# A change to a kernel

A Trainium2 kernel in raw Bass. Each change is traced through the code before it is run; then its result is given, and at the end why.

## The inputs

From the reference program:

~~~python
kernel_name = 'mk_conv_preact_d1_conv_nchw96_1ca507'
_drawn_inputs = setup_inputs
def setup_inputs(seed: int = 0):
    np.random.seed(seed)
    _w = jnp.asarray
    def _rec_inputs():
        import jax
        import jax.numpy as jnp
        _gk = jax.random.key(seed)
        x = -0.0001476 + 0.9999 * jax.random.normal(jax.random.fold_in(_gk, 1), (8, 96, 224, 224), jnp.float32)
        return x
    x = _rec_inputs()
    def _L0_conv_setup():
        import jax, jax.numpy as jnp
        import numpy as np
        WT_LEVELS = 3
        def haar2d(x):
            a = x[:, :, 0::2, 0::2]
            b = x[:, :, 0::2, 1::2]
            c = x[:, :, 1::2, 0::2]
            d = x[:, :, 1::2, 1::2]
            ll = (a + b + c + d) * 0.5
            lh = (a - b + c - d) * 0.5
            hl = (a + b - c - d) * 0.5
            hh = (a - b - c + d) * 0.5
            return jnp.stack([ll, lh, hl, hh], axis=2)
        def ihaar2d(co):
            ll, lh, hl, hh = (co[:, :, 0], co[:, :, 1], co[:, :, 2], co[:, :, 3])
            a = (ll + lh + hl + hh) * 0.5
            b = (ll - lh + hl - hh) * 0.5
            c = (ll + lh - hl - hh) * 0.5
            d = (ll - lh - hl + hh) * 0.5
            B, C, h, w = ll.shape
            top = jnp.stack([a, b], axis=-1).reshape(B, C, h, 2 * w)
            bot = jnp.stack([c, d], axis=-1).reshape(B, C, h, 2 * w)
            return jnp.stack([top, bot], axis=3).reshape(B, C, 2 * h, 2 * w)
        def dwconv(x, w):
            return jax.lax.conv_general_dilated(x, w, (1, 1), 'SAME', dimension_numbers=('NCHW', 'OIHW', 'NCHW'), feature_group_count=x.shape[1])
        key = jax.random.key(seed)
        ks = jax.random.split(key, 5)
        B, C, H, W, K, L = (8, 96, 224, 224, 5, WT_LEVELS)
        x = jax.random.normal(ks[0], (B, C, H, W), jnp.float32)
        base_w = jax.random.normal(ks[1], (C, 1, K, K), jnp.float32) * 0.1
        base_b = jax.random.normal(ks[2], (C,), jnp.float32) * 0.01
        base_scale = jnp.ones((1, C, 1, 1), jnp.float32)
        wconv_w = jax.random.normal(ks[3], (L, 4 * C, 1, K, K), jnp.float32) * 0.1
        wscale = jnp.full((L, 1, 4 * C, 1, 1), 0.1, jnp.float32)
        return {'x': x, 'base_w': base_w, 'base_b': base_b, 'base_scale': base_scale, 'wconv_w': wconv_w, 'wscale': wscale}
    _L0_conv_all = _L0_conv_setup()
    _L0_conv_in = {k: v for k, v in _L0_conv_all.items() if k in ('base_w', 'base_b', 'base_scale', 'wconv_w', 'wscale', )}
    del _L0_conv_all
    return {
        "x": x,
        "L0_conv_base_w": _L0_conv_in["base_w"],
        "L0_conv_base_b": _L0_conv_in["base_b"],
        "L0_conv_base_scale": _L0_conv_in["base_scale"],
        "L0_conv_wconv_w": _L0_conv_in["wconv_w"],
        "L0_conv_wscale": _L0_conv_in["wscale"],
    }
def setup_inputs(seed=0):
    import zlib
    import numpy as np
    out = dict(_drawn_inputs(seed))
    spreads = {'L0_conv_base_scale': (1.0, 0.2), 'L0_conv_wscale': (0.10000000149011612, 0.6)}
    factors = {'L0_conv_base_b': 6.488}
    for name, (base, spread) in spreads.items():
        noise = np.random.default_rng([zlib.crc32(name.encode()), seed]).standard_normal(out[name].shape)
        drawn = base * np.exp(spread * noise) if base else spread * noise
        out[name] = jnp.asarray(drawn.astype(out[name].dtype))
    for name, factor in factors.items():
        out[name] = (out[name] * factor).astype(out[name].dtype)
    return out
~~~

## The kernel

This version passes the check below. Parts that the changes do not touch are left out, as marked.

~~~python
from contextlib import ExitStack
import concourse.bass as bass
from concourse import mybir
def build(nc, x, base_w, base_b, base_scale, wconv_w, wscale, ident_c, avg_c, haar0_c, haar1_c, out):
    f32 = mybir.dt.float32
    f16 = mybir.dt.float16
    ALU = mybir.AluOpType
    ACT = mybir.ActivationFunctionType
    B, C, H, W = x.shape
    GC = 3
    R = 16
    RB = H // R
    P = RB * B
    NJ = W // 16
    NG = NJ // 2
    KS, PATCH = 5, 10
    LV = 3
    S_X, S_W = 4.0, 256.0
    SLOTS = 6
    FREE = R * W
    PIECE = 448
    MCOL, SHIFT = 144, B
    HC = W // 2
    QC = W // 4
    HB = HC // 2
    EPS = 1e-5
    PX = PATCH * 2 * 24
    EDGE = 2 * 48
    FIRST, PIECES = 16, 4
    STRIP = 8
    STRIPS = 32 // STRIP
    PXE = PX + EDGE
    BLOCKS = [(0, 3), (3, 6), (6, 9), (9, 12), (12, NJ)]
    REACH = [(max(16 * j0 - 4, 0), min(16 * j1 + 4, W)) for j0, j1 in BLOCKS]
    UNITS = len(BLOCKS)
    MEAN_AT, VAR_AT = 508, 510
    PARTS = 4
    PART = FREE // PARTS
    TWN = 8
    ctx = ExitStack()
    with ctx:
        def sb(name, shape, dt=f32):
            return ctx.enter_context(nc.sbuf_tensor(name, shape, dt))
        def sem(name):
            return ctx.enter_context(nc.semaphore(name))
        X = sb("X", [128, SLOTS, FREE])
        XN = sb("XN", [128, FREE])
        XHL = sb("XHL", [128, 2, 2, 4 * NG, MCOL], f16)
        XH, XL = XHL[:, 0, :, :, :], XHL[:, 1, :, :, :]
# ... lines 50 to 56 left out
        N1 = sb("N1", [128, 8 * HC])
        N2 = sb("N2", [128, 4 * QC])
        ident = sb("ident", [P, P])
        avg = sb("avg", [P, P])
# ... lines 61 to 64 left out
        bias = sb("bias", [128, C])
        ST = sb("ST", [128, GC * 8, 6])
        MV = sb("MV", [128, 2])
        GM = sb("GM", [128, 1])
        SQ = sb("SQ", [128, 8])
        RG = sb("RG", [128, 1])
        NB = sb("NB", [128, 1])
        ZP = sb("ZP", [C, LV, 4 * PATCH, 2, 38], f16)
        EC = sb("EC", [C, 32 * PXE + EDGE], f16)
        O2 = [ctx.enter_context(nc.psum_tensor(f"O{p}", [128, 2, 512], f32)) for p in range(2)]
        O = [[O2[p][:, b, :] for b in range(2)] for p in range(2)]
        S = [ctx.enter_context(nc.psum_tensor(f"S{p}", [128, 512], f32)) for p in range(2)]
        A2 = ctx.enter_context(nc.psum_tensor("A", [128, 2, 512], f32))
        A = [A2[:, b, :] for b in range(2)]
        off = [0]
        def carve(n):
            off[0] += n
            return XN[0:C, off[0] - n:off[0]]
        WCf, AAf, HHf = carve(LV * 4 * 25), carve(LV * 4 * 25), carve(LV * 4 * 25)
        BWf, WSf, BSf, ZZf = carve(25), carve(LV * 4), carve(1), carve(LV * 4 * PATCH * PATCH)
        EA = XHL[0:C, :, :, :, :].rearrange("p a b n m -> p (a b n m)")[:, 0:32 * PX]
        EB = X[0:C, 3:6, :].rearrange("p s n -> p (s n)").bitcast(f16)[:, 0:32 * PXE + EDGE]
        PLACE = (EA, EB, EC)
        ENTRY = (PX, PXE, PXE)
        TABLE = (32 * PX, 32 * PXE + EDGE, 32 * PXE + EDGE)
        table = [nc.dram_tensor(f"table{lv}", [C, TABLE[lv]], f16, kind="Internal") for lv in range(LV)]
# ... lines 91 to 111 left out
        h1_low = sem("h1_low")
        h2_full = sem("h2_full")
        h2_high = sem("h2_high")
        h2_low = sem("h2_low")
        top_done = sem("top_done")
        bottom_done = sem("bottom_done")
        top1_done = sem("top1_done")
        bottom1_done = sem("bottom1_done")
        o_done = sem("o_done")
        fin = sem("fin")
        last_added = sem("last_added")
        l2_done = sem("l2_done")
        n2_evac = sem("n2_evac")
        l1_done = sem("l1_done")
        n1_evac = sem("n1_evac")
        n1_ready = sem("n1_ready")
        xadd_done = sem("xadd_done")
        mv_ready = sem("mv_ready")
        vq_ready = sem("vq_ready")
        gn_first = sem("gn_first")
        var_ready = sem("var_ready")
        root_done = sem("root_done")
        stat_step = sem("stat_step")
        gn_ready = sem("gn_ready")
        block = ctx.enter_context(nc.Block())
        def at(per, ch, const=0):
            return per * ch + const
        def wait(eng, s, value):
            if value > 0:
                eng.wait_ge(s, value)
        def past_end(ch):
            return ch >= C
        def group_of(ch):
            return ch // GC
        def bank_view(bank, rows, cols):
            return bank[:, 0:rows * cols].rearrange("p (r w) -> p r w", r=rows)
        def pair(ch, v):
            return (UNITS * ch + v) % 2
        S_OF = {"h1a": 0, "h1b": 1, "h2": 0, "t0": 1, "t1": 0, "t2": 1, "t3": 0, "t4": 1, "t5": 0, "t6": 1}
        def s_bank(g):
            return S[S_OF[f"t{g}"]]
        def spread_places(lv, tile, entries=range(32)):
            for entry in entries:
                rp, c = (entry // 16, entry % 16) if lv == 0 else (entry // 8 % 2, 8 * (entry // 16) + entry % 8)
                c2, q = c // 2, 2 * rp + c % 2
                src = ZP[:, lv, PATCH * q:PATCH * q + PATCH, :, 14 - 2 * c2:38 - 2 * c2]
                place = entry * ENTRY[lv] + (EDGE if lv else 0)
                yield tile[:, place:place + PX].rearrange("p (n a b) -> p n a b", a=2, b=24), src
        def strip_leaving(ch):
            if 1 <= ch <= STRIPS:
                yield 2, ch - 1
            if STRIPS <= ch < 2 * STRIPS:
                yield 1, ch - STRIPS
            if 2 * STRIPS <= ch < 3 * STRIPS:
                yield 0, ch - 2 * STRIPS
        def strip_spread(ch):
            n = ch - STRIPS + 1
            return (1 - n // STRIPS, n % STRIPS) if 0 <= n < 2 * STRIPS else None
        def strip_entries(k):
            return range(STRIP * k, STRIP * k + STRIP)
        @block.sync
        def _(sp):
            def plane(t, place, q):
                return bass.AP(t.tensor, place + q * PART, [[FREE, RB], [C * H * W, B], [1, PART]])
            def x_place(ch):
                return ch * (H * W)
            def load_part(ch, q, place):
                s = ch % SLOTS
                wait(sp, stored[q], (ch - SLOTS + 1) * 16)
                sp.dma_start(X[0:P, s, q * PART:(q + 1) * PART], plane(x, place, q)).then_inc(x_in[s][q], 16)
            def store_part(ch, q, place):
                s = ch % SLOTS
                if ch == C - 1 and q > 0:
                    sp.wait_ge(last_added, q)
                else:
                    wait(sp, xadd_done, at(PARTS, ch, q + 1))
                sp.dma_start(plane(out, place, q), X[0:P, s, q * PART:(q + 1) * PART]).then_inc(stored[q], 16)
            def load_tw0(ch):
                b = ch % 2
                wait(sp, o_done, at(UNITS, ch, -UNITS))
                for r2 in range(4):
                    src = bass.AP(table[0], ch * TABLE[0], [[PX, 32], [1, PX]])
                    sp.dma_start(TW0[32 * r2:32 * r2 + 32, b, 2 * r2 * 48:2 * r2 * 48 + PX], src).then_inc(tw_in[b], 16)
            def half_tile(ch, tile, lv, half, row):
                b, n = ch % 2, PX + EDGE
                src = bass.AP(table[lv], ch * TABLE[lv], [[PXE, 32], [EDGE, 2], [1, n]])
                sp.dma_start(tile[64 * half:64 * half + 64, b, row * 48:row * 48 + n], src).then_inc(tw_in[b], 16)
            def load_tw1(ch):
                wait(sp, l1_done, at(2, ch, -2))
                for half in range(2):
                    half_tile(ch, TW1, 1, half, 4 * half)
            def load_tw2(ch):
                wait(sp, l2_done, at(1, ch, -1))
                for half in range(2):
                    half_tile(ch, TW2, 2, half, 0)
            sp.dma_start(WCf.rearrange("c (l n) -> c l n", l=LV),
                         wconv_w.rearrange("l (c s) a b -> c l (s a b)", s=4)).then_inc(weights_in, 16)
            sp.dma_start(BWf, base_w.rearrange("c a b -> c (a b)")).then_inc(weights_in, 16)
            sp.dma_start(WSf.rearrange("c (l n) -> c l n", l=LV),
                         wscale.rearrange("l (c s) -> c l s", s=4)).then_inc(weights_in, 16)
            sp.dma_start(BSf, base_scale.rearrange("(c o) -> c o", o=1)).then_inc(weights_in, 16)
            sp.dma_start(ident[:, :], ident_c).then_inc(consts_in, 16)
            sp.dma_start(avg[:, :], avg_c).then_inc(consts_in, 16)
            sp.dma_start(haar0f[:, :], haar0_c).then_inc(consts_in, 16)
            sp.dma_start(haar1f[:, :], haar1_c).then_inc(consts_in, 16)
            sp.dma_start(bias[:, :], base_b.partition_broadcast(128)).then_inc(consts_in, 16)
            for ch in range(GC):
                for q in range(PARTS):
                    load_part(ch, q, x_place(ch))
            for lv in range(LV):
                sp.wait_ge(spread[lv], 1)
                n = TABLE[lv] // PIECES
                sp.dma_start(table[lv].ap()[0:FIRST, :].rearrange("c (k n) -> c k n", n=n),
                             PLACE[lv][0:FIRST, 0:TABLE[lv]].rearrange("c (k n) -> c k n", n=n)).then_inc(table_first[lv], 16)
            sp.wait_ge(pads_clear, 4)
            for lv in range(LV):
                sp.wait_ge(table_first[lv], 16)
            load_tw0(0)
            load_tw1(0)
# ... lines 231 to 234 left out
            def store_strip(lv, k):
                if lv < 2:
                    sp.wait_ge(strip_ready, (1 - lv) * STRIPS + k + 1)
                n0, n1 = STRIP * k * ENTRY[lv], STRIP * (k + 1) * ENTRY[lv]
                if lv > 0 and k == STRIPS - 1:
                    n1 += EDGE
                sp.dma_start(table[lv].ap()[FIRST:C, n0:n1], EC[FIRST:C, n0:n1]).then_inc(strip_out[k], 16)
            for ch in range(C):
                if ch + 1 == FIRST:
                    for k in range(STRIPS):
                        sp.wait_ge(strip_out[k], LV * 16)
                more = not past_end(ch + 1)
                store = ch > 0
                load = store and not past_end(ch + 5)
                out_place = x_place(ch - 1) if store else 0
                in_place = x_place(ch + 5) if load else 0
                for q in range(PARTS + 1):
                    for turn, load_level in enumerate((load_tw0, load_tw2, load_tw1)):
# ... lines 253 to 262 left out
            for q in range(PARTS):
                sp.wait_ge(stored[q], C * 16)
        def n1_pairs(q0, q1, a):
            rows = q1 - q0
            v = N1[0:P, q0 * 2 * HC:q1 * 2 * HC].rearrange("p (r two c d) -> p r two c d", two=2, c=QC, d=2)
            n = N2[0:P, q0 * QC:q1 * QC].rearrange("p (r c o) -> p r c o", r=rows, o=1).to_broadcast([P, rows, QC, 2])
            return v[:, :, a, :, :], n
        def x_pairs(ch, q, a):
            v = X[0:P, ch % SLOTS, q * PART:(q + 1) * PART].rearrange("p (r two c d) -> p r two c d", two=2, c=HC, d=2)
            n = N1[0:P, q * 2 * HC:(q + 1) * 2 * HC].rearrange("p (r c o) -> p r c o", r=2, o=1).to_broadcast([P, 2, HC, 2])
            return v[:, :, a, :, :], n
        @block.gpsimd
        def _(pool):
            def n1_add(ch, parts):
                wait(pool, n1_evac, at(1, ch, 1))
                for a in range(2):
                    v, n = n1_pairs(0, parts, a)
                    op = nc.gpsimd.tensor_tensor(v, v, n, ALU.add)
                op.then_inc(n1_ready, 1)
            def x_add(ch, parts):
                wait(pool, n1_ready, at(1, ch, 1))
                wait(pool, fin, at(UNITS, ch, UNITS))
                for q in range(parts):
                    for a in range(2):
                        v, n = x_pairs(ch, q, a)
                        op = nc.gpsimd.tensor_tensor(v, v, n, ALU.add)
                    op.then_inc(xadd_done, 1)
            pool.wait_ge(table_first[0], 16)
            for b in range(2):
                for t in (XH, XL):
                    for m0, m1 in ((0, SHIFT), (SHIFT + P, MCOL)):
                        nc.gpsimd.memset(t[:, b, :, m0:m1], 0.0).then_inc(columns_clear, 1)
            for ch in range(C - 1):
                n1_add(ch, PARTS)
                x_add(ch, PARTS)
            n1_add(C - 1, 1)
            x_add(C - 1, 1)
        @block.scalar
        def _(act):
            nc.scalar.memzero(ZP[:, :, :, :, :]).then_inc(pads_clear, 1)
            def clear_edges(t):
                nc.scalar.memzero(t[:, 0:32 * PXE].rearrange("c (e n) -> c e n", n=PXE)[:, :, 0:EDGE]).then_inc(edges_clear, 1)
                nc.scalar.memzero(t[:, 32 * PXE:32 * PXE + EDGE]).then_inc(edges_clear, 1)
# ... lines 306 to 308 left out
            clear_edges(EC)
            act.wait_ge(consts_in, 80)
            nc.scalar.activation(haar0[:, :], haar0f[:, :], ACT.Copy).then_inc(haar_done, 1)
            nc.scalar.activation(haar1[:, :], haar1f[:, :], ACT.Copy).then_inc(haar_done, 1)
            act.wait_ge(patch_done, 1)
            act.wait_ge(edges_clear, 4)
            for dst, src in spread_places(2, EC):
                op = nc.scalar.activation(dst, src, ACT.Copy)
            op.then_inc(spread[2], 1)
            for t in (XH1, XL1, XH2, XL2):
                nc.scalar.memzero(t[:, :, :]).then_inc(pads_clear, 1)
            def high_t(ch, g):
                wait(act, t_full, at(NG, ch, g + 1))
                src = s_bank(g)[:, 0:4 * P].rearrange("p (j m) -> p j m", m=P)
                nc.scalar.activation(XH[:, ch % 2, 4 * g:4 * g + 4, SHIFT:SHIFT + P], src, ACT.Copy).then_inc(t_high, 1)
            def high_1(ch, h):
                n = 4 if h == 0 else NG - 4
                wait(act, h1_full, at(2, ch, h + 1))
                src = S[h][:, 0:n * P].rearrange("p (j m) -> p j m", m=P)
                nc.scalar.activation(XH1[:, 4 * h:4 * h + n, SHIFT:SHIFT + P], src, ACT.Copy).then_inc(h1_high, 1)
            def high_2(ch):
                wait(act, h2_full, at(1, ch, 1))
                src = S[0][:, 0:2 * P].rearrange("p (j m) -> p j m", m=P)
                nc.scalar.activation(XH2[:, :, SHIFT:SHIFT + P], src, ACT.Copy).then_inc(h2_high, 1)
            NORM = [(0, 4), (4, 8), (8, NJ)]
            NORM_GROUPS = (2, 4, NG)
            def normalise(ch, n):
                wait(act, gn_ready, group_of(ch) + 1)
                wait(act, t_full, at(NG, ch - 1, NORM_GROUPS[n]))
                j0, j1 = NORM[n]
                src = X[0:P, ch % SLOTS, :].rearrange("p (r j c) -> p j r c", r=R, c=16)[:, j0:j1, :, :]
                dst = XN[0:P, j0 * 256:j1 * 256].rearrange("p (j r c) -> p j r c", r=R, c=16)
                nc.scalar.activation(dst, src, ACT.Identity, scale=RG[0:P, 0:1], bias=NB[0:P, 0:1]).then_inc(norm_done, 1)
            def n2_out(ch):
                wait(act, l2_done, at(1, ch, 1))
                wait(act, n1_ready, at(1, ch))
                src = A2[0:P, :, 0:4 * 28].rearrange("p b (r c) -> p b r c", r=4)
                dst = N2[0:P, :].rearrange("p (r b c) -> p b r c", r=4, b=2)
                nc.scalar.activation(dst, src, ACT.Identity, scale=0.25 / (S_X * S_W),
                                     bias=bias[0:P, ch:ch + 1]).then_inc(n2_evac, 1)
            def n1_out(ch):
                wait(act, l1_done, at(2, ch, 2))
                wait(act, xadd_done, at(PARTS, ch))
                src = A2[0:P, :, 0:8 * HB].rearrange("p b (r c) -> p b r c", r=8)
                dst = N1[0:P, :].rearrange("p (r b c) -> p b r c", r=8, b=2)
                nc.scalar.activation(dst, src, ACT.Copy, scale=0.5 / (S_X * S_W)).then_inc(n1_evac, 1)
            def root(group):
                wait(act, var_ready, group + 1)
                nc.scalar.activation(SQ[0:P, 1:2], SQ[0:P, 0:1], ACT.Sqrt).then_inc(root_done, 1)
            def spread_strip(lv, k, n0, n1):
                for gone in range(k + 1) if lv == 0 else (k,):
                    act.wait_ge(strip_out[gone], (2 - lv) * 16)
                for dst, src in spread_places(lv, EC, strip_entries(k)[n0:n1]):
                    op = nc.scalar.activation(dst, src, ACT.Copy)
                return op
            root(0)
            normalise(0, 0)
            act.wait_ge(pads_clear, 8)
            act.wait_ge(columns_clear, 4)
            for g in (0, 1):
                high_t(0, g)
# ... lines 370 to 373 left out
            for g in (4, 5, 6):
                high_t(0, g)
            act.wait_ge(columns_clear, 8)
            for ch in range(C):
                more = not past_end(ch + 1)
# ... lines 379 to 407 left out
        def _(dve):
            links = [0]
            def link(op):
                links[0] += 1
                op.then_inc(chain, 1)
                dve.wait_ge(chain, links[0])
            dve.wait_ge(weights_in, 64)
            WC = WCf.rearrange("c (ls n) -> c ls n", n=25)
            link(nc.vector.tensor_tensor(WC, WC, WSf.rearrange("c (ls o) -> c ls o", o=1)
# ... lines 417 to 425 left out
            HV = HHf.rearrange("c (l x a b) -> c l x a b", l=LV, x=4, a=KS)
            Z = ZZf.rearrange("c (l q a b) -> c l q a b", l=LV, q=4, a=PATCH)
# ... lines 428 to 432 left out
            BW = BWf.rearrange("c (a b) -> c a b", a=KS)
# ... lines 434 to 437 left out
            link(op)
            dve.wait_ge(pads_clear, 1)
            ZR = ZZf.rearrange("c (l n b) -> c l n b", l=LV, b=PATCH)
            for lv in range(LV):
# ... lines 442 to 446 left out
            op.then_inc(patch_done, 1)
            dve.wait_ge(patch_done, 1)
            def spread_table(lv):
                for dst, src in spread_places(lv, PLACE[lv]):
                    op = nc.vector.tensor_copy(dst, src)
                op.then_inc(spread[lv], 1)
            def chan_stats(ch, c0, c1):
                for c in range(c0, c1):
                    dve.wait_ge(x_in[ch % SLOTS][c * PIECE // PART], (ch // SLOTS + 1) * 16)
                    op = nc.vector.bn_stats(ST[0:P, 8 * (ch % GC) + c, :], X[0:P, ch % SLOTS, c * PIECE:(c + 1) * PIECE])
                return op
            STEPS = 9
            def step(op, group, n):
                op.then_inc(stat_step, 1)
                dve.wait_ge(stat_step, group * STEPS + n)
            def stats_mean(op, group):
                step(op, group, 1)
                nc.vector.memset(SQ[0:P, 7:8], 0.0)
                nc.vector.bn_aggr(MV[0:P, :], ST[0:P, :, :].rearrange("p a b -> p (a b)")).then_inc(mv_ready, 1)
            def take_mean(group):
                return nc.vector.tensor_copy(GM[0:P, :], S[1][0:P, MEAN_AT:MEAN_AT + 1])
            def stats_var(op, group):
                step(op, group, 2)
                step(nc.vector.tensor_tensor(SQ[0:P, 2:3], MV[0:P, 0:1], GM[0:P, :], ALU.subtract), group, 3)
                nc.vector.scalar_tensor_tensor(SQ[0:P, 3:4], SQ[0:P, 2:3], SQ[0:P, 2:3], MV[0:P, 1:2], ALU.mult,
                                               ALU.add).then_inc(vq_ready, 1)
            def take_var(group):
                return nc.vector.tensor_scalar(SQ[0:P, 0:1], S[1][0:P, VAR_AT:VAR_AT + 1], EPS, None, ALU.add)
            def stats_scale(ch, group):
                wait(dve, root_done, group + 1)
                step(nc.vector.reciprocal(SQ[0:P, 4:5], SQ[0:P, 1:2]), group, 4)
                step(nc.vector.tensor_tensor(SQ[0:P, 5:6], SQ[0:P, 4:5], SQ[0:P, 4:5], ALU.mult), group, 5)
                step(nc.vector.tensor_tensor(SQ[0:P, 5:6], SQ[0:P, 5:6], SQ[0:P, 0:1], ALU.mult), group, 6)
                step(nc.vector.tensor_scalar(SQ[0:P, 5:6], SQ[0:P, 5:6], -0.5 * S_X, 1.5 * S_X, ALU.mult, ALU.add), group, 7)
                wait(dve, norm_done, at(3, ch))
                step(nc.vector.tensor_tensor(RG[0:P, :], SQ[0:P, 4:5], SQ[0:P, 5:6], ALU.mult), group, 8)
                step(nc.vector.scalar_tensor_tensor(NB[0:P, :], GM[0:P, :], -1.0, RG[0:P, :], ALU.mult, ALU.mult), group, 9)
                nc.vector.memset(SQ[0:P, 6:7], 0.0).then_inc(gn_ready, 1)
            def low_t(ch, g):
                wait(dve, t_high, at(NG, ch, g + 1))
                src = s_bank(g)[:, 0:4 * P].rearrange("p (j m) -> p j m", m=P)
                return nc.vector.tensor_tensor(XL[:, ch % 2, 4 * g:4 * g + 4, SHIFT:SHIFT + P], src,
                                               XH[:, ch % 2, 4 * g:4 * g + 4, SHIFT:SHIFT + P], ALU.subtract)
            def low_1(ch, h):
                n = 4 if h == 0 else NG - 4
                wait(dve, h1_high, at(2, ch, h + 1))
                src = S[h][:, 0:n * P].rearrange("p (j m) -> p j m", m=P)
                nc.vector.tensor_tensor(XL1[:, 4 * h:4 * h + n, SHIFT:SHIFT + P], src,
                                        XH1[:, 4 * h:4 * h + n, SHIFT:SHIFT + P], ALU.subtract).then_inc(h1_low, 1)
            def low_2(ch):
                wait(dve, h2_high, at(1, ch, 1))
                src = S[0][:, 0:2 * P].rearrange("p (j m) -> p j m", m=P)
                nc.vector.tensor_tensor(XL2[:, :, SHIFT:SHIFT + P], src, XH2[:, :, SHIFT:SHIFT + P],
                                        ALU.subtract).then_inc(h2_low, 1)
            def final(ch, v):
                wait(dve, o_done, at(UNITS, ch, v + 1))
                wait(dve, fin, at(UNITS, ch, v))
                e0, e1 = REACH[v]
                t = X[0:P, ch % SLOTS, :].rearrange("p (b r w) -> p b r w", b=2, r=8)[:, :, :, e0:e1]
                o = O2[pair(ch, v)][0:P, :, 0:8 * (e1 - e0)].rearrange("p b (r w) -> p b r w", r=8)
                nc.vector.scalar_tensor_tensor(t, o, 1.0 / (S_X * S_W), t, ALU.mult, ALU.add).then_inc(fin, 1)
            spread_table(0)
            dve.wait_ge(edges_clear, 2)
            spread_table(1)
            for ch in range(GC):
                op = chan_stats(ch, 0, 8)
            stats_mean(op, 0)
            dve.wait_ge(gn_first, 1)
            stats_var(take_mean(0), 0)
            dve.wait_ge(gn_first, 2)
            take_var(0).then_inc(var_ready, 1)
            stats_scale(0, 0)
            for g in range(NG):
                low_t(0, g).then_inc(t_low, 1)
            for ch in range(C):
# ... lines 522 to 541 left out
                if stats:
                    last = chan_stats(ch + 4, 7, 8)
                if ch == 0:
                    chan_stats(4, 0, 4)
                if more:
                    for g in (2, 3):
                        low_t(ch + 1, g).then_inc(t_low, 1)
                if ch == 0:
                    chan_stats(4, 4, 8)
                if fresh:
                    stats_mean(last, group_of(ch) + 1)
                final(ch, 3)
                if more:
                    op = low_t(ch + 1, 4)
                    if fresh:
                        op = take_mean(group_of(ch) + 1)
                        op.then_inc(t_low, 1)
                        wait(dve, t_low, at(NG, ch + 1, 5))
                        op = nc.vector.memset(SQ[0:P, 7:8], 0.0)
                        stats_var(op, group_of(ch) + 1)
                    else:
                        op.then_inc(t_low, 1)
                    low_t(ch + 1, 5).then_inc(t_low, 1)
                final(ch, 4)
                if more:
                    op = low_t(ch + 1, 6)
                    if fresh:
                        take_var(group_of(ch) + 1).then_inc(var_ready, 1)
                        op = nc.vector.memset(SQ[0:P, 7:8], 0.0)
                    op.then_inc(t_low, 1)
                    if fresh:
                        stats_scale(ch + 2, group_of(ch) + 1)
            wait(dve, n1_evac, at(1, C - 1, 1))
            for a in range(2):
                v, n = n1_pairs(1, PARTS, a)
                op = nc.vector.tensor_tensor(v, v, n, ALU.add)
            link(op)
            wait(dve, fin, at(UNITS, C - 1, UNITS))
            for q in range(1, PARTS):
                for a in range(2):
                    v, n = x_pairs(C - 1, q, a)
                    op = nc.vector.tensor_tensor(v, v, n, ALU.add)
                op.then_inc(last_added, 1)
        @block.tensor
        def _(pe):
            def average(group, var):
                pe.wait_ge(vq_ready if var else mv_ready, group + 1)
                src, place = (SQ[0:P, 3:4], VAR_AT) if var else (MV[0:P, 0:1], MEAN_AT)
                return nc.tensor.matmul(S[1][0:P, place:place + 1], avg[:, :], src, start=True, stop=True)
            def free_for_t(ch, g):
                if g == 0:
                    return h1_low, at(2, ch - 1, 2)
                if g == 1:
                    return h2_low, at(1, ch - 1, 1)
                return t_low, at(NG, ch, g - 1)
            def transposes(ch, g, averaged=None):
                wait(pe, norm_done, at(3, ch, (1, 1, 2, 2, 3, 3, 3)[g]))
                s, value = free_for_t(ch, g)
                wait(pe, s, value)
                bank = s_bank(g)
                for n in range(4):
                    j = 2 * g + n % 2
                    at_n = (2 * j + n // 2) * 128
                    op = nc.tensor.transpose(bank[:, n * P:(n + 1) * P], XN[0:P, at_n:at_n + 128], ident[:, :])
                if averaged is not None:
                    op = average(averaged, g == 6)
                op.then_inc(t_full, 1)
            def add(bank, lhs, rhs, begun):
                op = nc.tensor.matmul(bank, lhs, rhs, start=not begun[0], stop=True, skip_group_check=True)
                begun[0] = True
                return op
            def haar_1(ch):
                wait(pe, t_low, at(NG, ch, NG))
                for h in range(2):
                    n = 4 if h == 0 else NG - 4
                    for part, t in enumerate((XH, XL)):
                        for c in range(4):
                            src = t[:, ch % 2, 16 * h + c:16 * h + 4 * n:4, SHIFT:SHIFT + P]
                            dst = S[h][32 * c:32 * c + 32, 0:n * P].rearrange("p (j m) -> p j m", m=P)
                            op = nc.tensor.matmul(dst, haar0[:, :], src, start=part == 0, stop=part == 1,
                                                  skip_group_check=True)
                    op.then_inc(h1_full, 1)
            def haar_2(ch):
                wait(pe, h1_low, at(2, ch, 2))
                for part, t in enumerate((XH1, XL1)):
                    for c in range(4):
                        g = 4 * (c // 2) + c % 2
                        src = t[:, g:g + 3:2, SHIFT:SHIFT + P]
                        dst = S[0][32 * c:32 * c + 32, 0:2 * P].rearrange("p (j m) -> p j m", m=P)
                        op = nc.tensor.matmul(dst, haar1[:, :], src, start=part == 0, stop=part == 1,
                                              skip_group_check=True)
                op.then_inc(h2_full, 1)
            PRODUCTS = ((0, 0), (0, 1), (1, 0))
            TOP, BOTTOM, ALL = slice(0, 64), slice(64, 128), slice(0, 128)
            def weights(tile, ch, rows, r0, r1, part, c0, c1):
                return tile[rows, ch % 2, :].rearrange("p (r a c) -> p r a c", a=2, c=24)[:, r0:r1, part, c0:c1]
            def columns(v):
                e0, e1 = REACH[v]
                for j in range(*BLOCKS[v]):
                    a0, a1 = max(16 * j - 4, e0), min(16 * j + 20, e1)
                    yield j, a0 - e0, a1 - e0, a0 - (16 * j - 4), a1 - (16 * j - 4)
            def own(ch, v, begun):
                width = REACH[v][1] - REACH[v][0]
                for j, a0, a1, w0, w1 in columns(v):
                    for part, wp in PRODUCTS:
                        for s in range(2):
                            n = 4 * (j // 2) + 2 * s + j % 2
                            lhs = (XL if part else XH)[:, ch % 2, n, SHIFT:SHIFT + 128]
                            dst = bank_view(O[pair(ch, v)][s], 8, width)[:, :, a0:a1]
                            op = add(dst, lhs, weights(TW0, ch, ALL, 4, 12, wp, w0, w1), begun[s])
                return op
            def outer(ch, v, begun):
                width = REACH[v][1] - REACH[v][0]
                for j, a0, a1, w0, w1 in columns(v):
                    for part, wp in PRODUCTS:
                        t = XL if part else XH
                        n = 4 * (j // 2) + j % 2
                        top = add(bank_view(O[pair(ch, v)][1], 8, width)[:, 4:8, a0:a1], t[TOP, ch % 2, n, 2 * SHIFT:2 * SHIFT + 128],
                            weights(TW0, ch, TOP, 0, 4, wp, w0, w1), begun[1])
                        bottom = add(bank_view(O[pair(ch, v)][0], 8, width)[:, 0:4, a0:a1], t[BOTTOM, ch % 2, n + 2, 0:128],
                                     weights(TW0, ch, BOTTOM, 12, 16, wp, w0, w1), begun[0])
                top.then_inc(top_done, 1)
                bottom.then_inc(bottom_done, 1)
            def inner(ch, v, begun):
                wait(pe, top_done, at(6, ch, v + 1))
                wait(pe, bottom_done, at(6, ch, v + 1))
                width = REACH[v][1] - REACH[v][0]
                for j, a0, a1, w0, w1 in columns(v):
                    for part, wp in PRODUCTS:
                        t = XL if part else XH
                        n = 4 * (j // 2) + j % 2
                        add(bank_view(O[pair(ch, v)][1], 8, width)[:, 0:4, a0:a1], t[BOTTOM, ch % 2, n, SHIFT:SHIFT + 128],
                            weights(TW0, ch, BOTTOM, 12, 16, wp, w0, w1), begun[1])
                        op = add(bank_view(O[pair(ch, v)][0], 8, width)[:, 4:8, a0:a1],
                                 t[TOP, ch % 2, n + 2, SHIFT:SHIFT + 128],
                                 weights(TW0, ch, TOP, 0, 4, wp, w0, w1), begun[0])
                return op
            def columns_1(g, b):
                a0, a1 = max(16 * g - 4, HB * b), min(16 * g + 20, HB * b + HB)
                return a0 - HB * b, a1 - HB * b, a0 - (16 * g - 4), a1 - (16 * g - 4)
            def own_1(ch, groups, begun):
                for g in groups:
                    for part, wp in PRODUCTS:
                        lhs = (XL1 if part else XH1)[:, g, SHIFT:SHIFT + 128]
                        for b in range(2):
                            a0, a1, w0, w1 = columns_1(g, b)
                            if a0 < a1:
                                op = add(bank_view(A[b], 8, HB)[:, :, a0:a1], lhs,
                                         weights(TW1, ch, ALL, 4, 12, wp, w0, w1), begun[b])
                return op
            def outer_1(ch, b):
                for g in range(4):
                    g_top, g_bottom = (g, 3 + g) if b == 0 else (3 + g, g)
                    a0, a1, w0, w1 = columns_1(g_top, b)
                    c0, c1, x0, x1 = columns_1(g_bottom, 1 - b)
                    for part, wp in PRODUCTS:
                        t = XL1 if part else XH1
                        top = add(bank_view(A[b], 8, HB)[:, 4:8, a0:a1], t[TOP, g_top, 2 * SHIFT:2 * SHIFT + 128],
                                  weights(TW1, ch, TOP, 0, 4, wp, w0, w1), [True])
                        bottom = add(bank_view(A[1 - b], 8, HB)[:, 0:4, c0:c1], t[BOTTOM, g_bottom, 0:128],
                                     weights(TW1, ch, BOTTOM, 12, 16, wp, x0, x1), [True])
                return top, bottom
            def outer_1_first(ch):
                top, bottom = outer_1(ch, 0)
                top.then_inc(top1_done, 1)
                bottom.then_inc(bottom1_done, 1)
            def outer_1_second(ch):
                wait(pe, top1_done, at(1, ch, 1))
                wait(pe, bottom1_done, at(1, ch, 1))
                for op in outer_1(ch, 1):
                    op.then_inc(l1_done, 1)
            def level_2(ch, n, rows, bank, c0, begun):
                a0, a1 = max(c0 - 4, 28 * bank), min(c0 + 20, 28 * bank + 28)
                for row in range(3):
                    for part, wp in PRODUCTS:
                        lhs = (XL2 if part else XH2)[rows, n, (2 - row) * SHIFT:(2 - row) * SHIFT + 128]
                        yield add(bank_view(A[bank], 4, 28)[:, :, a0 - 28 * bank:a1 - 28 * bank], lhs,
                                  weights(TW2, ch, rows, 4 * row, 4 * row + 4, wp, a0 - c0 + 4, a1 - c0 + 4), begun[bank])
            def side_by_side(one, other):
                for pair in zip(one, other):
                    pass
                return pair
            def period(ch):
                more = not past_end(ch + 1)
                fresh = ch % GC == 1 and not past_end(ch + 2)
                begun = [[[False], [False]] for _ in range(UNITS)]
                pe.wait_ge(tw_in[ch % 2], (ch // 2 + 1) * (16 * TWN))
                if ch == 0:
                    pe.wait_ge(t_low, NG)
                wait(pe, fin, at(UNITS, ch, -1))
                outer(ch, 0, begun[0])
                if ch > 0:
# ... lines 734 to 738 left out
                own(ch, 0, begun[0]).then_inc(o_done, 1)
                wait(pe, fin, at(UNITS, ch, 0))
                own(ch, 1, begun[1])
                haar_2(ch)
                outer(ch, 1, begun[1])
                wait(pe, fin, at(UNITS, ch, 1))
                outer(ch, 2, begun[2])
                inner(ch, 1, begun[1]).then_inc(o_done, 1)
                inner(ch, 2, begun[2])
                own(ch, 2, begun[2]).then_inc(o_done, 1)
                if more:
                    transposes(ch + 1, 0)
                    transposes(ch + 1, 1)
                wait(pe, fin, at(UNITS, ch, 2))
                own(ch, 3, begun[3])
                if more:
                    transposes(ch + 1, 2)
                    transposes(ch + 1, 3)
                outer(ch, 3, begun[3])
                begun2 = [[False], [False]]
                wait(pe, h2_low, at(1, ch, 1))
                wait(pe, n1_evac, at(1, ch))
                side_by_side(level_2(ch, 0, TOP, 0, 0, begun2), level_2(ch, 0, BOTTOM, 1, 32, begun2))
                inner(ch, 3, begun[3]).then_inc(o_done, 1)
                wait(pe, fin, at(UNITS, ch, 3))
                outer(ch, 4, begun[4])
                top, bottom = side_by_side(level_2(ch, 1, TOP, 0, 16, begun2), level_2(ch, 1, BOTTOM, 1, 48, begun2))
                top.then_inc(top_done, 1)
                bottom.then_inc(bottom_done, 1)
                inner(ch, 4, begun[4])
                wait(pe, bottom_done, at(6, ch, 6))
                for op in level_2(ch, 1, TOP, 1, 16, begun2):
                    pass
                op.then_inc(l2_done, 1)
                if more:
                    transposes(ch + 1, 4, group_of(ch) + 1 if fresh else None)
                    transposes(ch + 1, 5)
                own(ch, 4, begun[4]).then_inc(o_done, 1)
                begun1 = [[False], [False]]
                wait(pe, n2_evac, at(1, ch, 1))
                own_1(ch, range(4), begun1)
                if more:
                    transposes(ch + 1, 6, group_of(ch) + 1 if fresh else None)
                own_1(ch, range(4, NG), begun1)
            pe.wait_ge(consts_in, 80)
            pe.wait_ge(haar_done, 2)
            average(0, False).then_inc(gn_first, 1)
            average(0, True).then_inc(gn_first, 1)
# ... lines 787 to 792 left out
def kernel(x, L0_conv_base_w, L0_conv_base_b, L0_conv_base_scale, L0_conv_wconv_w, L0_conv_wscale):
# ... lines 794 to 797 left out
    B, C, H, W = x.shape
    L = L0_conv_wconv_w.shape[0]
    RB = H // 16
# ... lines 801 to 821 left out
    args = [nc.dram_tensor(f"in_{n}", a.shape, f, kind="ExternalInput").ap() for n, a in arrays.items()]
    out = nc.dram_tensor("out", (B, C, H, W), f, kind="ExternalOutput").ap()
# ... lines 824 to 826 left out
~~~

## The check

Each version is built for the chip and then run in the instruction-level simulator with its race detector on. The run must end, and the outputs must be finite and agree with the reference within bounds. A version can fail by a data race, a semaphore race, a deadlock, NaN or inf, wrong values, a read of memory that it has not written, or a refusal by the build. The simulator fills memory that was never written with NaN and refuses most reads of bytes that still belong to an earlier tile. The race detector takes semaphore waits and drains, with what follows from them, as order. Queue order serves between TensorE's matmuls and transposes, except in the row-tile case below; on another engine it does not order a compute instruction's write after an earlier compute instruction's read, whatever the distance. It also counts as data races, when nothing orders them, two engines on one PSUM bank and 32-partition quadrant, reads included; two matmuls from different row tiles of one tiling mode into one bank and quadrant; and two Pool instructions in which different Q7 cores both read or both write the same 16 partitions, the cores being counted from each operand's start partition. A wait on an engine's compute instruction covers its earlier compute instructions. Most reads of SBUF or PSUM bytes last written under another tensor's name are refused, padding included.

## Change 1, to the kernel above

~~~diff
--- before.py
+++ after.py
@@ -22,6 +22,7 @@
     MCOL, SHIFT = 144, B
     HC = W // 2
     QC = W // 4
+    REACH_2 = QC // 2 + 8
     HB = HC // 2
     EPS = 1e-5
     PX = PATCH * 2 * 24
@@ -121,6 +122,7 @@
         fin = sem("fin")
         last_added = sem("last_added")
         l2_done = sem("l2_done")
+        n2_half = sem("n2_half")
         n2_evac = sem("n2_evac")
         l1_done = sem("l1_done")
         n1_evac = sem("n1_evac")
@@ -201,7 +203,7 @@
                 for half in range(2):
                     half_tile(ch, TW1, 1, half, 4 * half)
             def load_tw2(ch):
-                wait(sp, l2_done, at(1, ch, -1))
+                wait(sp, l2_done, at(2, ch, -2))
                 for half in range(2):
                     half_tile(ch, TW2, 2, half, 0)
             sp.dma_start(WCf.rearrange("c (l n) -> c l n", l=LV),
@@ -275,6 +277,7 @@
         def _(pool):
             def n1_add(ch, parts):
                 wait(pool, n1_evac, at(1, ch, 1))
+                wait(pool, n2_evac, at(1, ch, 1))
                 for a in range(2):
                     v, n = n1_pairs(0, parts, a)
                     op = nc.gpsimd.tensor_tensor(v, v, n, ALU.add)
@@ -340,12 +343,12 @@
                 dst = XN[0:P, j0 * 256:j1 * 256].rearrange("p (j r c) -> p j r c", r=R, c=16)
                 nc.scalar.activation(dst, src, ACT.Identity, scale=RG[0:P, 0:1], bias=NB[0:P, 0:1]).then_inc(norm_done, 1)
             def n2_out(ch):
-                wait(act, l2_done, at(1, ch, 1))
+                wait(act, l2_done, at(2, ch, 2))
                 wait(act, n1_ready, at(1, ch))
-                src = A2[0:P, :, 0:4 * 28].rearrange("p b (r c) -> p b r c", r=4)
+                src = A2[0:P, :, 0:4 * REACH_2].rearrange("p b (r c) -> p b r c", r=4)[:, :, :, 0:QC // 2]
                 dst = N2[0:P, :].rearrange("p (r b c) -> p b r c", r=4, b=2)
                 nc.scalar.activation(dst, src, ACT.Identity, scale=0.25 / (S_X * S_W),
-                                     bias=bias[0:P, ch:ch + 1]).then_inc(n2_evac, 1)
+                                     bias=bias[0:P, ch:ch + 1]).then_inc(n2_half, 1)
             def n1_out(ch):
                 wait(act, l1_done, at(2, ch, 2))
                 wait(act, xadd_done, at(PARTS, ch))
@@ -505,6 +508,12 @@
                 t = X[0:P, ch % SLOTS, :].rearrange("p (b r w) -> p b r w", b=2, r=8)[:, :, :, e0:e1]
                 o = O2[pair(ch, v)][0:P, :, 0:8 * (e1 - e0)].rearrange("p b (r w) -> p b r w", r=8)
                 nc.vector.scalar_tensor_tensor(t, o, 1.0 / (S_X * S_W), t, ALU.mult, ALU.add).then_inc(fin, 1)
+            def n2_add(ch):
+                wait(dve, l2_done, at(2, ch, 2))
+                wait(dve, n2_half, at(1, ch, 1))
+                n = N2[0:P, :].rearrange("p (r c) -> p r c", r=4)[:, :, QC // 2:REACH_2]
+                a = A[0][0:P, 0:4 * REACH_2].rearrange("p (r c) -> p r c", r=4)[:, :, QC // 2:REACH_2]
+                nc.vector.scalar_tensor_tensor(n, a, 0.25 / (S_X * S_W), n, ALU.mult, ALU.add).then_inc(n2_evac, 1)
             spread_table(0)
             dve.wait_ge(edges_clear, 2)
             spread_table(1)
@@ -551,6 +560,7 @@
                 if fresh:
                     stats_mean(last, group_of(ch) + 1)
                 final(ch, 3)
+                n2_add(ch)
                 if more:
                     op = low_t(ch + 1, 4)
                     if fresh:
@@ -572,6 +582,7 @@
                     if fresh:
                         stats_scale(ch + 2, group_of(ch) + 1)
             wait(dve, n1_evac, at(1, C - 1, 1))
+            wait(dve, n2_evac, at(1, C - 1, 1))
             for a in range(2):
                 v, n = n1_pairs(1, PARTS, a)
                 op = nc.vector.tensor_tensor(v, v, n, ALU.add)
@@ -663,8 +674,8 @@
                 top.then_inc(top_done, 1)
                 bottom.then_inc(bottom_done, 1)
             def inner(ch, v, begun):
-                wait(pe, top_done, at(6, ch, v + 1))
-                wait(pe, bottom_done, at(6, ch, v + 1))
+                wait(pe, top_done, at(UNITS, ch, v + 1))
+                wait(pe, bottom_done, at(UNITS, ch, v + 1))
                 width = REACH[v][1] - REACH[v][0]
                 for j, a0, a1, w0, w1 in columns(v):
                     for part, wp in PRODUCTS:
@@ -710,12 +721,13 @@
                 wait(pe, bottom1_done, at(1, ch, 1))
                 for op in outer_1(ch, 1):
                     op.then_inc(l1_done, 1)
-            def level_2(ch, n, rows, bank, c0, begun):
-                a0, a1 = max(c0 - 4, 28 * bank), min(c0 + 20, 28 * bank + 28)
+            def level_2(ch, n, rows, begun):
+                bank, c0, e0 = (0, 16 * n, 0) if rows == TOP else (1, 32 + 16 * n, QC // 2)
+                a0, a1 = max(c0 - 4, 0), min(c0 + 20, QC)
                 for row in range(3):
                     for part, wp in PRODUCTS:
                         lhs = (XL2 if part else XH2)[rows, n, (2 - row) * SHIFT:(2 - row) * SHIFT + 128]
-                        yield add(bank_view(A[bank], 4, 28)[:, :, a0 - 28 * bank:a1 - 28 * bank], lhs,
+                        yield add(bank_view(A[bank], 4, REACH_2)[:, :, a0 - e0:a1 - e0], lhs,
                                   weights(TW2, ch, rows, 4 * row, 4 * row + 4, wp, a0 - c0 + 4, a1 - c0 + 4), begun[bank])
             def side_by_side(one, other):
                 for pair in zip(one, other):
@@ -758,18 +770,13 @@
                 begun2 = [[False], [False]]
                 wait(pe, h2_low, at(1, ch, 1))
                 wait(pe, n1_evac, at(1, ch))
-                side_by_side(level_2(ch, 0, TOP, 0, 0, begun2), level_2(ch, 0, BOTTOM, 1, 32, begun2))
+                side_by_side(level_2(ch, 0, TOP, begun2), level_2(ch, 1, BOTTOM, begun2))
                 inner(ch, 3, begun[3]).then_inc(o_done, 1)
                 wait(pe, fin, at(UNITS, ch, 3))
                 outer(ch, 4, begun[4])
-                top, bottom = side_by_side(level_2(ch, 1, TOP, 0, 16, begun2), level_2(ch, 1, BOTTOM, 1, 48, begun2))
-                top.then_inc(top_done, 1)
-                bottom.then_inc(bottom_done, 1)
+                for op in side_by_side(level_2(ch, 1, TOP, begun2), level_2(ch, 0, BOTTOM, begun2)):
+                    op.then_inc(l2_done, 1)
                 inner(ch, 4, begun[4])
-                wait(pe, bottom_done, at(6, ch, 6))
-                for op in level_2(ch, 1, TOP, 1, 16, begun2):
-                    pass
-                op.then_inc(l2_done, 1)
                 if more:
                     transposes(ch + 1, 4, group_of(ch) + 1 if fresh else None)
                     transposes(ch + 1, 5)
~~~

### Trace

1. The diff, in order.
- `REACH_2 = QC // 2 + 8`: QC is 56, so REACH_2 is 36.
- New semaphore `n2_half`.
- `load_tw2` waits `l2_done` at 2ch-2.
- Pool `n1_add` also waits `n2_evac` at ch+1.
- `n2_out` (ACT) waits `l2_done` 2ch+2, reads both A banks with row pitch 36, takes 28 columns, and increments `n2_half`.
- New DVE `n2_add` reads A[0] columns 28:36, updates N2 and increments `n2_evac`; it is called after `final(ch, 3)`.
- The DVE tail waits `n2_evac` at C.
- `inner` counts `top_done`/`bottom_done` by 5 instead of 6.
- `level_2` ties TOP to A[0] and BOTTOM to A[1].
- `period` reorders the level 2 calls, puts two `l2_done` increments on the second pair, and drops the `bottom_done` wait and the third `level_2` call.

2. Column arithmetic of `level_2`. TOP n=0: c0=0, columns 0..20, weights 4..24. TOP n=1: c0=16, columns 12..36, weights 0..24. BOTTOM n=0: c0=32, columns 28..52, local 0..24, weights 0..24. BOTTOM n=1: c0=48, columns 44..56, local 16..28, weights 0..12. The old code split TOP n=1 into 12..28 on bank 0 and 28..36 on bank 1, with weights 0..16 and 16..24. The products are the same; only the place of 28..36 moved. `rows == TOP` compares slices by value, so the choice of bank is right. Four rows of 36 make 144 fp32, inside one bank.

3. Do the start flags leave stale sums? Bank 0 starts with TOP n=0 on columns 0..20. The Trainium skill's PSUM page says `first_mm` clears the bits of the whole bank over the written quadrants, and a later matmul overwrites where a bit is clear. So 20..36 is overwritten by the first n=1 product to reach it, then accumulated. Bank 1 now starts with BOTTOM n=1 on local 16..28; n=0 then overwrites 0..16 and adds on 16..24. Local 28..36 of bank 1 is not written by this pass. Is it read? `n2_out` slices `[:, :, :, 0:QC // 2]`, and `n2_add` takes only A[0]. Not read.

4. Row tiles. TOP and BOTTOM run concurrently, but every TOP product goes to A[0] and every BOTTOM product to A[1]. The removed `wait(pe, bottom_done, at(6, ch, 6))` protected the TOP matmul into bank 1, which is gone too. Before the pass, `wait(pe, n1_evac, at(1, ch))` covers the crossed `outer_1` writes. After it, `own_1` and later `outer_1` follow `wait(pe, n2_evac, at(1, ch, 1))`. Did the removed wait also guard an O bank? `outer(ch+1, 0)` reuses the pair of unit 3 after fin 5ch+4, and `outer(ch+1, 1)` reuses that of unit 4 after fin 5ch+5. Those waits suffice.

5. `top_done` counts. Outer runs for units 0,1,2,3,4 in that order, giving 5 per channel with the level 2 increments removed. For ch=0, inner 1 waits 2, inner 3 waits 4, inner 4 waits 5. For ch=1, inner 1 waits 7: five plus outer 0 and outer 1. For ch=95, inner 4 waits 480 = 5·96. Each is reached before its wait. The place of `inner(ch, 0)` lies in left-out lines 734 to 738 of `period`; its count 5ch+1 is met by `outer(ch, 0)`, printed above them.

6. `l2_done` counts. `level_2` yields nine ops, and `side_by_side` returns the final pair, so each channel adds 2. `n2_out(0)` waits 2, `n2_out(95)` waits 192. Both last matmuls are needed for the value, and a wait covers the earlier ones. `load_tw2(ch)` reuses the buffer of ch-2, complete at 2(ch-1) = 2ch-2. For ch=2 that is 2. Correct.

7. `n2_add` operands. N2 is [128, 224], viewed as 4 rows of 56; columns 28:36 match the `(r b c)` layout where b=1, c=0..8. A[0] gives [112, 4, 8], and so does n. One input is PSUM and one SBUF, within the PSUM page's limit of one tensor input from PSUM. The scale 0.25/(S_X*S_W) equals that of `n2_out`, and bias enters once. In and out name the same elements.

8. Ordering on N2 and A. `n2_add` waits `n2_half` ch+1, so ACT's write of N2 and read of A[0] are complete; no bank collision. Its `n2_evac` releases PE for `own_1` and Pool for `n1_add`. Can `n2_out(ch+1)` overwrite N2 too early? It waits `n1_ready` ch+1, incremented after Pool passed `n2_evac` ch+1. The DVE tail reads N2 after `wait(dve, n2_evac, at(1, C - 1, 1))`, which closes the same-engine read after write. `n2_half` cannot run ahead of its wait, by the same chain.

9. Could the new DVE stall deadlock? `n2_add(ch)` needs the second level 2 pair. PE before it waits fin 5ch+3, given by finals 0..2, and `inner(ch, 3)` needs only PE's own increments. None of this needs the DVE ops behind `n2_add`. ACT must then reach `n2_out(ch)`, whose place is in left-out lines 379 to 407. Ops ahead of it could be `high_t(ch+1, 4)` and 5: their transposes wait t_low 7(ch+1)+3 and +4, met by `low_t` 2 and 3, issued before `final(ch, 3)`. With `fresh`, transposes 4 needs `mv_ready`, from `stats_mean`, also earlier. `high_t(ch+1, 6)` needs `low_t(ch+1, 4)`, behind `n2_add`; but PE issues transposes 6 only after the `n2_evac` wait, so the passing version must already have `n2_out` ahead of it on ACT. The same argument puts `root` and the fresh `normalise` later. `n1_ready` ch comes from Pool's `n1_add(ch-1)`, which needs `n1_evac` ch and `n2_evac` ch, both independent of DVE's present position. No cycle appears.

10. DVE neighbours: `final(ch, 3)` touches X and O, `low_t(ch+1, 4)` touches XL and S[1]. Neither shares bytes with N2 or A. The call is unconditional, so at ch=95 it also runs and the tail count 96 is reached.

11. Weighing. The riskiest new access is the read and update of N2 with A[0] by `n2_add`; `wait(dve, n2_half, at(1, ch, 1))` before it and `wait(pe, n2_evac, at(1, ch, 1))` after it close it. The residual doubt is ACT's order in unseen lines, which step 9 bounds. The forecast is that the version passes.

Verdict before the run: it passes the check (chance of passing: 90 in 100).

### Result

The version passed the check. It also gave the right result on a Trainium2 chip.

## Why change 1 passed

A near version read memory that it had not written, or went out of bounds:

~~~text
RuntimeError: Attempt to read data for psum tensor A (id: 5) accessed memory that's partially uninitialized
~~~

From that version to this one:

~~~diff
--- before.py
+++ after.py
@@ -23,4 +23,5 @@
     HC = W // 2
     QC = W // 4
+    REACH_2 = QC // 2 + 8
     HB = HC // 2
     EPS = 1e-5
@@ -345,5 +346,7 @@
                 wait(act, l2_done, at(2, ch, 2))
                 wait(act, n1_ready, at(1, ch))
-                nc.scalar.activation(N2[0:P, :], A[0][0:P, 0:4 * QC], ACT.Identity, scale=0.25 / (S_X * S_W),
+                src = A2[0:P, :, 0:4 * REACH_2].rearrange("p b (r c) -> p b r c", r=4)[:, :, :, 0:QC // 2]
+                dst = N2[0:P, :].rearrange("p (r b c) -> p b r c", r=4, b=2)
+                nc.scalar.activation(dst, src, ACT.Identity, scale=0.25 / (S_X * S_W),
                                      bias=bias[0:P, ch:ch + 1]).then_inc(n2_half, 1)
             def n1_out(ch):
@@ -509,6 +512,7 @@
                 wait(dve, l2_done, at(2, ch, 2))
                 wait(dve, n2_half, at(1, ch, 1))
-                nc.vector.scalar_tensor_tensor(N2[0:P, :], A[1][0:P, 0:4 * QC], 0.25 / (S_X * S_W), N2[0:P, :], ALU.mult,
-                                               ALU.add).then_inc(n2_evac, 1)
+                n = N2[0:P, :].rearrange("p (r c) -> p r c", r=4)[:, :, QC // 2:REACH_2]
+                a = A[0][0:P, 0:4 * REACH_2].rearrange("p (r c) -> p r c", r=4)[:, :, QC // 2:REACH_2]
+                nc.vector.scalar_tensor_tensor(n, a, 0.25 / (S_X * S_W), n, ALU.mult, ALU.add).then_inc(n2_evac, 1)
             spread_table(0)
             dve.wait_ge(edges_clear, 2)
@@ -719,10 +723,10 @@
                     op.then_inc(l1_done, 1)
             def level_2(ch, n, rows, begun):
-                bank, c0 = (0, 16 * n) if rows == TOP else (1, 32 + 16 * n)
+                bank, c0, e0 = (0, 16 * n, 0) if rows == TOP else (1, 32 + 16 * n, QC // 2)
                 a0, a1 = max(c0 - 4, 0), min(c0 + 20, QC)
                 for row in range(3):
                     for part, wp in PRODUCTS:
                         lhs = (XL2 if part else XH2)[rows, n, (2 - row) * SHIFT:(2 - row) * SHIFT + 128]
-                        yield add(bank_view(A[bank], 4, QC)[:, :, a0:a1], lhs,
+                        yield add(bank_view(A[bank], 4, REACH_2)[:, :, a0 - e0:a1 - e0], lhs,
                                   weights(TW2, ch, rows, 4 * row, 4 * row + 4, wp, a0 - c0 + 4, a1 - c0 + 4), begun[bank])
             def side_by_side(one, other):
~~~

The place most easily broken is the read of the level 2 sums, because each bank now receives only part of a row.

TOP products write columns 0..36 of `A[0]`. BOTTOM products write level columns 28..56 into `A[1]`, at local 0..28 after `a0 - e0`. `n2_out` reads `[:, :, :, 0:QC // 2]`, 28 columns of each bank, all written. `n2_add` reads `QC // 2:REACH_2`, columns 28..36 of `A[0]`, also written. Local 28..36 of `A[1]` is neither written by level 2 nor read by its evacuation.

The near version kept pitch `QC` and read `A[0][0:P, 0:4 * QC]`: 56 columns a row where only 0..36 were written. Its `n2_add` likewise read `A[1]` from column 0, where writes covered 28..56. The message names tensor A as "partially uninitialized". It does not name the instruction; likely it is `n2_out(0)`, since `n2_add` waits for `n2_half` and `own_1` has not yet filled the banks. On later channels those columns would hold level 1 sums (not run).

The deciding rule, that every element which an evacuating instruction reads from PSUM must have been written, comes from the check and the message.

Order is kept by `wait(dve, n2_half, at(1, ch, 1))` before the update and by the waits on `n2_evac` in PE, Pool and the DVE tail.

The trace in hindsight. The forecast was right. Step 3 decided it: it followed which columns each bank receives and which slices are read, with step 2's ranges (0..36 and local 0..28) behind it. None of them is false. Recounted: nine ops per `level_2` call, two `l2_done` per channel (192 at the end), `top_done` 480 at channel 95, `t_low` 7(ch+1)+3 and +4. Step 11 ranked the ordering of N2 and `A[0]` as the riskiest access, while the near version failed on coverage, which step 3 had closed. Step 5 on `inner(ch, 0)` and step 9 on ACT's order rested partly on left-out lines; the pass settles both doubts for this version.

To carry over. When a change splits overlapping matmul output between PSUM banks and sums it at evacuation, list the columns written in each bank and compare them with every column that each evacuating instruction reads, on the first pass in particular.
